# A change to a kernel

A Trainium2 kernel in Tile. Each change is traced through the code before it is run; then its result is given, and at the end why.

## The inputs

From the reference program:

~~~python
kernel_name = 'mk_adaln_attn_ffn_d1_seqx_r4_c226a1'
~~~

The reference program's inputs, by name, type and shape:

~~~text
x: float32 [8, 512, 256]
cond_1024: float32 [8, 256]
L0_cond_gate_w: float32 [768, 4]
L0_cond_gate_b: float32 [4]
L0_cond_time_w: float32 [256, 8]
L0_cond_time_b: float32 [8]
L0_cond_ew1: float32 [4, 256, 1024]
L0_cond_eb1: float32 [4, 1024]
L0_cond_ew2: float32 [4, 1024, 256]
L0_cond_eb2: float32 [4, 256]
L0_cond_sw1: float32 [256, 1024]
L0_cond_sb1: float32 [1024]
L0_cond_sw2: float32 [1024, 256]
L0_cond_sb2: float32 [256]
L0_attn_Wq: float32 [256, 512]
L0_attn_Wk: float32 [256, 512]
L0_attn_Wv: float32 [256, 512]
L0_attn_betas: float32 [1, 8, 1, 64]
L0_attn_Wo: float32 [512, 256]
L0_cond2_w_q: float32 [256, 256]
L0_cond2_b_q: float32 [256]
L0_cond2_w_k: float32 [256, 256]
L0_cond2_b_k: float32 [256]
L0_cond2_w_v: float32 [256, 256]
L0_cond2_b_v: float32 [256]
L0_cond2_w_o: float32 [256, 256]
L0_cond2_b_o: float32 [256]
L0_cond2_w_f1: float32 [256, 1024]
L0_cond2_b_f1: float32 [1024]
L0_cond2_w_f2: float32 [1024, 256]
L0_cond2_b_f2: float32 [256]
L0_cond2_w_ada: float32 [256, 1536]
L0_cond2_b_ada: float32 [1536]
L0_ffn_wqkv: float32 [2, 256, 1536]
L0_ffn_q_scale: float32 [2, 64]
L0_ffn_k_scale: float32 [2, 64]
L0_ffn_wo: float32 [2, 512, 256]
L0_ffn_ln_g: float32 [2, 256]
L0_ffn_ln_b: float32 [2, 256]
L0_ffn_w1: float32 [2, 256, 1364]
L0_ffn_b1: float32 [2, 1364]
L0_ffn_w2: float32 [2, 682, 256]
L0_ffn_b2: float32 [2, 256]
~~~

## The kernel

This version passes the check below. Parts that the changes do not touch are left out, as marked.

~~~python
import math
from contextlib import ExitStack
import numpy as np
import concourse.bass as bass
import concourse.tile as tile
from concourse import mybir
from concourse.masks import make_identity
from concourse._compat import with_exitstack
F32 = mybir.dt.float32
BF16 = mybir.dt.bfloat16
AF = mybir.ActivationFunctionType
ALU = mybir.AluOpType
AX = mybir.AxisListType
PSUM = bass.MemoryType.PSUM
P = 128
NB, SEQ, DIM = 8, 512, 256
NT = SEQ // P
NE, HID = 4, 1024
TOPK = 2
NFC = HID // P
HEAD, WRIST = SEQ // 3, 2 * (SEQ // 3)
AH, ADK, NSEG = 8, 64, 8
CH, CHD = 16, 16
LH, LDK = 8, 64
GHID = int(DIM * 4 * 2 / 3)
NGC = -(-GHID // P)
TAIL = GHID - (NGC - 1) * P
# ... lines 28 to 35 stand in the diff
BETA_RATIO = _beta(CHD / 2, 0.5) / _beta(DIM / 2, 0.5)
EPS = 1e-7
MAX_TANH = float(np.float32(1.0 - 1e-5))
MAX_LEN = math.atanh(MAX_TANH)
E_ROW = 4 * HID + NFC
C_BF1 = 0
C_LAYER = C_BF1 + NFC
LAYER_COLS = 4 + 2 * NGC
N_COLS = C_LAYER + 2 * LAYER_COLS
class Core:
    def __init__(self, tc):
        self.tc, self.nc = tc, tc.nc
    def mm(self, out, lhsT, rhs, start=True, stop=True):
        self.nc.tensor.matmul(out, lhsT=lhsT, rhs=rhs, start=start, stop=stop)
# ... lines 50 to 56 stand in the diff
        if not hold:
            live += [t for t in [next(tasks, None)] if t is not None]
        if not live:
            return
        said = [(t, next(t, StopIteration)) for t in live]
        live = [t for t, r in said if r is not StopIteration]
        hold = any(r is HOLD for _, r in said)
def persistent(k, pool):
    nc = k.nc
# ... lines 66 to 80 left out
def conditioning(k, A, gate):
    nc, tc = k.nc, k.tc
    k.pick = gate.tile([P, NB, TOPK, 4], F32, name="pick")
    k.erow = gate.tile([P, NB, TOPK], mybir.dt.int32, name="erow")
    k.w5T = gate.tile([NE + 1, NB], F32, name="w5T")
    with tc.tile_pool(name="c0", bufs=1, side="right") as p, tc.tile_pool(
        name="c0ps", bufs=1, space=PSUM
    ) as ps:
# ... lines 89 to 92 left out
        rows = p.tile([1, 3 * NE + 6 * DIM], F32, name="rows0")
# ... lines 94 to 96 left out
        for t, n in (
# ... lines 98 to 101 left out
            (rows, "rows0"),
# ... lines 103 to 115 left out
        for i in range(3):
# ... lines 117 to 120 left out
            k.mm(ada_ps, k.ones[:1, :NB], rows[:, 3 * NE :][:, sl], False, True)
# ... lines 122 to 142 left out
        k.mm(mod_ps[:, :NE], k.ones[:1, :NB], rows[:, :NE], False, True)
        for kc in range(2):
            k.mm(mod_ps[:, NE:], cT[:, 1, kc, :], tw[:, kc, :], kc == 0, False)
        k.mm(mod_ps[:, NE:], k.ones[:1, :NB], rows[:, NE : 3 * NE], False, True)
# ... lines 147 to 149 left out
        nc.vector.scalar_tensor_tensor(
            lg, mod[:, NE : 2 * NE], 1.0, mod[:, :NE], ALU.add, ALU.mult
# ... lines 152 to 155 left out
        sc = p.tile([NB, NE], F32, name="sc")
        nc.scalar.activation(sc, lg, AF.Exp, bias=st[:, 0:1])
        nc.vector.reduce_sum(st[:, 1:2], sc, AX.X)
        nc.vector.reciprocal(st[:, 2:3], st[:, 1:2])
        nc.vector.tensor_scalar_mul(sc, sc, st[:, 2:3])
        rank = p.tile([NB, NE], F32, name="rank")
        beat = p.tile([NB, NE], F32, name="beat")
        nc.vector.tensor_scalar(rank, sc, sc[:, 0:1], None, ALU.is_lt)
        for f in range(1, NE):
            nc.vector.tensor_scalar(beat, sc, sc[:, f : f + 1], None, ALU.is_lt)
            nc.vector.tensor_add(rank, rank, beat)
        for f in range(NE - 1):
            nc.vector.tensor_scalar(
                beat[:, f + 1 :], sc[:, f + 1 :], sc[:, f : f + 1], None, ALU.is_equal
# ... lines 170 to 173 left out
        nc.vector.tensor_scalar(beat, rank, float(TOPK), None, ALU.is_lt)
        nc.vector.tensor_mul(w5[:, :NE], beat, sc)
# ... lines 176 to 183 left out
        for j in range(TOPK):
            w, e = q[:, j, 2:3], q[:, j, 3:4]
            nc.vector.tensor_scalar(beat, rank, float(j), None, ALU.is_equal)
# ... lines 187 to 190 left out
            for i, off in ((0, 2.0), (1, 1.0)):
                nc.vector.tensor_scalar(
                    q[:, j, i : i + 1], e, off, w, ALU.not_equal, ALU.mult
# ... lines 194 to 205 left out
        nc.vector.tensor_scalar(
            k.erow, k.pick[:, :, :, 3], float(P), num[:, NE : NE + 1], ALU.mult, ALU.add
        )
def mixture(k, A, wS, pw, eb2, mask5):
    nc, tc = k.nc, k.tc
    with tc.tile_pool(name="a", bufs=2, side="right") as p, tc.tile_pool(
        name="aps", bufs=1, space=PSUM
    ) as ps:
        ones = p.tile([P, SEQ], F32, name="ones_row", bufs=1)
        nc.gpsimd.memset(ones, 1.0)
        for b in range(NB):
            wR = []
            for j in range(TOPK):
# ... lines 219 to 225 left out
                wR.append(w)
            wm = p.tile([P, TOPK, SEQ], F32, tag="wm", name="wm")
            for j in range(TOPK):
                for i, (lo, hi) in enumerate(((0, HEAD), (HEAD, WRIST), (WRIST, SEQ))):
# ... lines 230 to 232 left out
            xT = p.tile([P, 2, SEQ], F32, tag="xT", name="xT")
            for kc in range(2):
                tp = ps.tile([P, SEQ], F32, tag="tp", name="tp", bufs=1)
# ... lines 236 to 241 left out
            py = [ps.tile([P, SEQ], F32, tag="py", name="py", bufs=4) for _ in range(2)]
            todo = []
            def second(j, fc, hT):
                w2 = (wS if j < 0 else wR[j])[:, 2 * HID : 4 * HID]
                w2 = w2.rearrange("p (f d) -> p f d", f=NFC)
                for oc in range(2):
                    k.mm(
                        py[oc],
                        w2[:, fc, oc * P : (oc + 1) * P],
                        hT,
                        j < 0 and fc == 0,
                        False,
                    )
            for j in range(-1, TOPK):
                w = wS if j < 0 else wR[j]
                w1 = w[:, : 2 * HID].rearrange("p (c f) -> p c f", c=2)
                for fc in range(NFC):
                    ph = ps.tile([P, SEQ], F32, tag="ph", name="ph", bufs=3)
                    hT = p.tile([P, SEQ], F32, tag="hT", name="hT", bufs=4)
                    for kc in range(2):
                        k.mm(ph, w1[:, kc, fc * P : (fc + 1) * P], xT[:, kc, :], kc == 0, kc == 1)
                    nc.scalar.activation(
                        hT, ph, AF.Gelu_apprx_tanh, bias=w[:, 4 * HID + fc : 4 * HID + fc + 1]
# ... lines 265 to 267 left out
                    todo.append((j, fc, hT))
                    if len(todo) > 2:
                        second(*todo.pop(0))
            for t in todo:
                second(*t)
            m5 = p.tile([NE + 1, SEQ], F32, tag="m5", name="m5")
# ... lines 274 to 277 left out
def memory_attention(k, wB, betas):
# ... lines 279 to 284 left out
    with tc.tile_pool(name="b", bufs=2) as p, tc.tile_pool(
        name="bps", bufs=2, space=PSUM
    ) as ps:
        gate = p.tile([P, 2, AH * ADK], F32, name="gate", bufs=1)
        nc.scalar.activation(gate[:, 0, :], betas, AF.Sigmoid)
        nc.vector.tensor_scalar(gate[:, 1, :], gate[:, 0, :], -1.0, 1.0, ALU.mult, ALU.add)
# ... lines 291 to 295 left out
        pr = p.tile([P, AH, P], F32, name="pr", bufs=1)
        nc.gpsimd.memset(pr, 0.0)
# ... lines 298 to 306 left out
        def elu1(src, out):
            e = p.tile([P, SEQ], F32, tag="e", name="e")
            nc.scalar.activation(e, src, AF.Exp)
            nc.gpsimd.tensor_scalar_min(e, e, 1.0)
            nc.vector.scalar_tensor_tensor(out, src, 0.0, e, ALU.max, ALU.add)
        def project(b):
            qT = p.tile([P, np_, SEQ], F32, tag="qT", name="qT", bufs=1)
            kT = p.tile([P, np_, SEQ], F32, tag="kT", name="kT", bufs=1)
            sqT = p.tile([P, np_, SEQ], F32, tag="sqT", name="sqT", bufs=1)
# ... lines 316 to 326 left out
            for pair in range(np_):
                f = slice(pair * P, (pair + 1) * P)
                for w, dst in ((wk, kT), (wq, qT)):
# ... lines 330 to 332 left out
                    if w is wk:
                        skT = p.tile([P, SEQ], F32, tag="skT", name="skT")
                        elu1(pp, skT)
                        todo.append((pair, skT))
# ... lines 337 to 339 left out
                if pair:
                    flip(*todo.pop(0))
            for t in range(NT):
# ... lines 343 to 345 left out
                v2 = pp.rearrange("p (a h d) -> p a h d", a=np_, h=2)
                g2 = gate[:, 0, :].rearrange("p (a h d) -> p a h d", a=np_, h=2)
                for h in range(2):
                    nc.vector.tensor_mul(
                        vg[:, t, :, h * 65 : h * 65 + 64], v2[:, :, h, :], g2[:, :, h, :]
                    )
                nc.vector.tensor_mul(
                    v1[b % 2][:, t, :, :64],
                    pp.rearrange("p (h d) -> p h d", h=AH),
                    gate[:, 1, :].rearrange("p (h d) -> p h d", h=AH),
                )
                if t == 0:
                    flip(*todo.pop(0))
            for s in range(NSEG - 1):
# ... lines 360 to 367 left out
                for rows, o, i in ((slice(0, 64), 0, 0), (slice(64, P), 65, 64)):
                    nc.vector.tensor_add(
                        st[rows, s + 1, :, o : o + 65],
                        st[rows, s, :, o : o + 65],
                        inc[rows, :, i : i + 65],
                    )
            yield
        def attend(b, t):
            qT, kT, sqT = T[b]
            sc = big("sc").rearrange("p (h q) -> p h q", h=2)[:, :, : np_ * 64]
            sc = sc.rearrange("p h (a j) -> p h a j", a=np_)
            for half in range(2):
                s = slice(t * P + 64 * half, t * P + 64 * half + 64)
                for pair in range(np_):
                    for h in range(2):
                        r = slice(64 * h, 64 * h + 64)
                        k.mm(
                            sc[64 * half : 64 * half + 64, h, pair, :],
# ... lines 386 to 398 left out
            nc.vector.tensor_reduce(mx, sc, AX.X, ALU.max)
            sb = p.tile([P, 2, np_, 64], F32, tag="sb", name="sb")
            nc.vector.tensor_sub(sb, sc, mx.unsqueeze(3).to_broadcast([P, 2, np_, 64]))
            pt = pr.rearrange("p (a h) j -> p h a j", h=2)
# ... lines 403 to 419 left out
            for h in range(AH):
                k.tr(tp[:, h, :], pr[:, h, :])
# ... lines 422 to 424 left out
            dot = big("dot").rearrange("p (h j) -> p h j", h=AH)
            for h in range(AH):
                k.mm(dot[:, h, :65], prT[:, h, :], v1[b % 2][:, t, h, :])
            rl = p.tile([P, AH], F32, tag="rl", name="rl")
            nc.vector.reciprocal(rl, dot[:, :, 64])
            d = p.tile([P, AH, 64], F32, tag="d", name="d")
            nc.vector.tensor_mul(
                d, dot[:, :, :64], rl.unsqueeze(2).to_broadcast([P, AH, 64])
# ... lines 433 to 443 left out
            for c in range(4):
                k.mm(o, attT[:, c, :], wo[:, c, :], c == 0, c == 3)
            x = k.X[:, b * NT + t, :]
            nc.vector.tensor_add(x, x, o)
            nc.sync.dma_start(out=k.x1[b, t * P : (t + 1) * P, :], in_=x)
        def tasks():
            for b in range(NB):
                yield project(b)
# ... lines 452 to 464 stand in the diff
    def new(self, n, tag):
        bufs = 1 if n > 3 * NT and tag != "h2" else 2
        return self.pool.tile([P, n], F32, tag=f"{self.name}_{tag}{n}", name=tag, bufs=bufs)
    def inverse(self, n2, tag):
        nc, w = self.k.nc, n2.shape[1]
        c, r = self.new(w, f"{tag}c"), self.new(w, f"{tag}r")
        nc.vector.tensor_scalar_max(c, n2, EPS * EPS)
        if w <= NT:
# ... lines 473 to 479 stand in the diff
        n = self.new(n2.shape[1], f"{tag}n")
        self.k.nc.vector.tensor_mul(n, c, r)
        return n, r
    def shorten(self, n2, by=1.0, tag="sh"):
        _, r = yield from self.inverse(n2, tag)
        self.k.nc.vector.tensor_scalar(r, r, MAX_LEN * by, by, ALU.mult, ALU.min)
        return r
    def log(self, n2):
# ... lines 488 to 508 stand in the diff
    nc, tc = k.nc, k.tc
    D = DIM
    wqkv = wC[:, : 6 * D].rearrange("p (c f) -> p c f", c=2)
    wo = wC[:, 6 * D : 8 * D].rearrange("p (c f) -> p c f", c=2)
    w1 = wC[:, 8 * D : 16 * D].rearrange("p (c f) -> p c f", c=2)
    w2 = wC[:, 16 * D :].rearrange("p (c f) -> p c f", c=NFC)
    b_qkv, b_o, b_f2 = rows[:, : 3 * D], rows[:, 3 * D : 4 * D], rows[:, 4 * D :]
    nq = CH // 4
    with tc.tile_pool(name="c", bufs=1, side="right") as p, tc.tile_pool(
        name="csm", bufs=2, side="right"
    ) as sm, tc.tile_pool(name="cps", bufs=1, space=PSUM) as ps:
        qk_tok = [p.tile([P, 2, NT, 4, 32], F32, name=f"qk_tok{i}") for i in range(2)]
        v_aug = [p.tile([P, NT, 4, 32], F32, name=f"v_aug{i}") for i in range(4)]
        for i, t in enumerate(v_aug):
# ... lines 523 to 528 left out
        S, Q = {}, {}
        norms = {n: Norms(k, sm, n) for n in ("b", "m", "e0", "e1")}
        def bank(name):
            return ps.tile([P, 512], F32, tag="bank", name=name, bufs=7)
        def ada_rows(b, lo, n, tag):
            out = p.tile([P, n, D], F32, tag=tag, name=tag)
            nc.sync.dma_start(
                out=out.rearrange("p n d -> p (n d)"),
                in_=k.ada[b : b + 1, lo * D : (lo + n) * D].to_broadcast([P, n * D]),
# ... lines 538 to 545 stand in the diff
            mv = mv.rearrange("p (t c) -> p t c", t=NT)
            for t in range(NT):
                nc.vector.bn_stats(bn[:, t, :], xs[t])
                nc.vector.bn_aggr(mv[:, t, :], bn[:, t, :])
                if t == 1:
# ... lines 551 to 560 stand in the diff
            nc.vector.tensor_mul(a, a, var)
# ... lines 562 to 580 stand in the diff
            out = p.tile([P, 2, SEQ], F32, tag="vT", name="vT", bufs=2)
            for kc in range(2):
# ... lines 583 to 636 stand in the diff
                    nc.vector.scalar_tensor_tensor(
                        xs[t - 1], u[:, t - 1, :], cb[:, t - 1 : t], xs[t - 1],
                        ALU.mult, ALU.add,
                    )
                if t < NT:
                    nc.scalar.activation(xs[t], xs[t], AF.Copy, scale=e[:, t : t + 1])
                yield
        def tiles(b):
            return [k.X[:, b * NT + t, :] for t in range(NT)]
        def begin(b):
            nm = norms["b"]
            rows = ada_rows(b, 0, 2, "ada_a")
            v = p.tile([P, NT, D], F32, tag="v_b", name="v")
            v2, x2 = yield from modulated(nm, tiles(b), rows[:, 0, :], rows[:, 1, :], v)
            f = yield from nm.shorten(v2)
            vT = yield from flip(v)
            u = p.tile([P, NT, 3 * D], F32, tag="u_b", name="u", bufs=2)
            h2 = nm.new(NT * 48, "h2")
            sq = {}
            halves = [(t, lo, hi) for t in range(NT) for lo, hi in ((0, 512), (512, 768))]
            for i in range(len(halves) + 4):
                if i >= 4 and i % 2 == 0:
                    t = i // 2 - 2
                    nc.vector.reduce_sum(
                        h2[:, t * 48 : (t + 1) * 48],
                        sq.pop(t).rearrange("p (h d) -> p h d", d=CHD),
                        AX.X,
                    )
                if i >= 3 and i % 2 and i // 2 - 1 < NT:
                    t = i // 2 - 1
                    sq[t] = p.tile([P, 3 * D], F32, tag="sq", name="sq")
                    nc.scalar.activation(sq[t], u[:, t, :], AF.Square)
                if 1 <= i <= len(halves):
                    t, lo, hi = halves[i - 1]
                    nc.vector.scalar_tensor_tensor(
                        u[:, t, lo:hi], pp, f[:, t : t + 1], b_qkv[:, lo:hi], ALU.mult, ALU.add
                    )
                if i < len(halves):
                    t, lo, hi = halves[i]
# ... lines 676 to 682 stand in the diff
            c2 = nm.new(NT * 3, "c2")
            nc.vector.tensor_mul(c2, cf, cf)
            h3 = h2.rearrange("p (s h) -> p s h", h=CH)
            wide = lambda a: a.unsqueeze(2).to_broadcast([P, NT * 3, CH])
            nc.vector.tensor_mul(h3, h3, wide(c2))
            yield
            fh = yield from nm.shorten(h2)
            fh3 = fh.rearrange("p (s h) -> p s h", h=CH)
            nc.vector.tensor_mul(fh3, fh3, wide(cf))
            S[b] = dict(u=u, fh=fh, x2=x2)
        def heads(g):
            b, a = divmod(g, nq)
            u = S[b]["u"].rearrange("p t (i h d) -> p i t h d", i=3, d=CHD)
# ... lines 696 to 701 stand in the diff
                    dst[:, :, :, :CHD],
# ... lines 703 to 708 stand in the diff
            for i in range(3):
                if i:
                    dst = p.tile([P, SEQ], F32, tag="qk"[i - 1] + "T", name="qkT", bufs=2)
                    nc.scalar.copy(dst, tps.pop(0))
                    Q[g].append(dst)
                if i < 2:
                    tps.append(bank("qkT"))
                    for t in range(NT):
                        k.tr(
# ... lines 718 to 724 stand in the diff
                for h in range(4):
                    k.mm(
                        oT[32 * h : 32 * h + 32, :],
                        v_aug[g % 4][:, jt, h, :],
                        pts[h // 2][:, h % 2, :],
                        jt == 0,
# ... lines 731 to 739 stand in the diff
                b, a = divmod(g, nq)
                tp = bank("oTok")
# ... lines 742 to 748 stand in the diff
                    S[b]["o"] = p.tile([P, NT, D], F32, tag="o", name="o", bufs=2)
                o = S[b]["o"][:, :, 4 * a * CHD : 4 * (a + 1) * CHD]
                nc.vector.tensor_mul(
                    o.rearrange("p t (h d) -> p t h d", h=4),
                    tp[:, :, :, :CHD],
# ... lines 754 to 760 stand in the diff
                for jt in range(NT):
                    pts, ss = [], []
                    for h in range(4):
                        s = bank("s")
                        r = slice(32 * h, 32 * h + CHD)
                        k.mm(s, kT[r, jt * P : (jt + 1) * P], qT[r, :])
                        ss.append(s)
                    for h in range(4):
                        if h % 2 == 0:
                            pts.append(p.tile([P, 2, SEQ], F32, tag="pt", name="pt", bufs=4))
# ... lines 771 to 774 left out
                    pend.append((g, jt, pts, oT))
                    if len(pend) > 1:
                        values(*pend.pop(0))
                    yield
            values(*pend.pop(0))
            yield
        def middle(b):
            nm, o, x2, xs = norms["m"], S[b]["o"], S[b]["x2"], tiles(b)
            gate = ada_rows(b, 2, 1, "ada_m")[:, 0, :]
            h2 = nm.new(NT * CH, "oh2")
            for t in range(NT + 1):
                if t:
                    nc.vector.reduce_sum(
                        h2[:, (t - 1) * CH : t * CH],
                        sq.rearrange("p (h d) -> p h d", d=CHD),
# ... lines 790 to 796 stand in the diff
            nc.vector.tensor_mul(h2, h2, w)
            nc.vector.tensor_mul(h2, h2, w)
            o2 = nm.new(NT, "o2")
            nc.vector.reduce_sum(o2, h2.rearrange("p (t h) -> p t h", h=CH), AX.X)
            f = yield from nm.shorten(o2)
            w3 = w.rearrange("p (t h) -> p t h", h=CH)
            nc.vector.tensor_mul(w3, w3, f.unsqueeze(2).to_broadcast([P, NT, CH]))
            for i in range(2):
# ... lines 805 to 808 left out
                eng.tensor_mul(o3, o3, w2c.unsqueeze(2).to_broadcast([P, 2 * CH, CHD]))
            yield
            oT = yield from flip(o)
            acc = [nm.new(NT, f"j_{i}") for i in ("u2", "a2", "xa")]
            pps = {}
            def project():
                for t in range(NT):
                    pps[t] = bank("wo")[:, :D]
# ... lines 817 to 824 stand in the diff
            for _ in sums(xs, o, gate, acc, evict, lambda t: t in pps):
                next(pr, None)
                yield
            yield from joined(nm, xs, x2, o, acc)
            waiting.append(b)
        def end(b):
            nm, xs = norms[f"e{b % 2}"], tiles(b)
            rows = ada_rows(b, 3, 2, "ada_e")
            v = p.tile([P, NT, D], F32, tag="v_e", name="v", bufs=2)
            v2, x2 = yield from modulated(nm, xs, rows[:, 0, :], rows[:, 1, :], v)
            f = yield from nm.shorten(v2)
            for t in range(NT):
                nc.scalar.activation(v[:, t, :], v[:, t, :], AF.Copy, scale=f[:, t : t + 1])
            yield
# ... lines 839 to 865 stand in the diff
                    for fc in range(NFC):
                        k.mm(
                            pp, uT[:, fc, t * P : (t + 1) * P], w2[:, fc, :], fc == 0, fc == NFC - 1
                        )
                        if fc == NFC // 2 - 1:
                            yield
# ... lines 872 to 893 stand in the diff
                yield
# ... lines 895 to 918 stand in the diff
    np_ = LH // 2
    I, D = LH * LDK, DIM
    nt = 2 * NB * NT
    with tc.tile_pool(name="d", bufs=1) as p, tc.tile_pool(
        name="dsm", bufs=2
    ) as sm, tc.tile_pool(name="dps", bufs=1, space=PSUM) as ps:
        win32 = p.tile([P, 2 * P], F32, tag="scl", name="win32")
        nc.gpsimd.dma_start(out=win32, in_=A["cst_win"])
# ... lines 927 to 931 left out
        W, S = {}, {}
# ... lines 933 to 937 left out
        def load_attention(l):
            wqkv = p.tile([P, 2, 3 * I], F32, tag="wqkv", name="wqkv", bufs=2)
            nc.sync.dma_start(out=wqkv, in_=A["w_qkv"][l].rearrange("p (c f) -> p c f", c=2))
            wo = p.tile([P, 4, D], F32, tag="wo", name="wo", bufs=2)
            nc.scalar.dma_start(
                out=wo, in_=A["w_d"][l][:, : 4 * D].rearrange("p (c f) -> p c f", c=4)
# ... lines 944 to 952 left out
        def load_ffn(l):
            w1 = p.tile([P, 2, W1_COLS], F32, tag="w1", name="w1")
            w2 = p.tile([P, NGC, D], F32, tag="w2", name="w2w")
            m = 4 * D + 2 * W1_COLS
            nc.sync.dma_start(
                out=w1, in_=A["w_d"][l][:, 4 * D : m].rearrange("p (c f) -> p c f", c=2)
# ... lines 959 to 962 left out
            b2 = p.tile([P, D], F32, tag="b2", name="b2", bufs=2)
            nc.gpsimd.dma_start(out=b2, in_=A["rows_d"][l].to_broadcast([P, D]))
            W["w1", l], W["w2", l], W["b2", l] = w1, w2, b2
        def project(m):
# ... lines 967 to 969 left out
            if t == 0:
                hT = p.tile([P, 2, SEQ + 2], F32, tag="hT", name="hT", bufs=2)
                nc.gpsimd.memset(hT[:, 1, 0:1], 0.0)
                S["hT"] = hT
                S["kT", n] = p.tile([P, np_, SEQ], F32, tag="kT", name="kT", bufs=2)
# ... lines 975 to 985 left out
            for i, o in enumerate((*pqk, pv)):
# ... lines 987 to 996 left out
            heads = lambda a: a.rearrange("p (s h d) -> p s h d", s=2, h=LH)
# ... lines 998 to 1002 left out
            t1, t2, sq = tmp("t1"), tmp("t2"), tmp("sq")
            for i in range(2):
                cs = slice(i * I, (i + 1) * I)
                nc.scalar.copy(qk[:, cs], pqk[i])
                nc.vector.tensor_mul(
                    heads(t1)[:, i],
# ... lines 1009 to 1011 left out
            x, y2 = heads(qk), heads(t2)
            nc.gpsimd.tensor_mul(y2[:, :, :, :h], x[:, :, :, h:], tab(1, 0, h))
            nc.gpsimd.tensor_mul(y2[:, :, :, h:], x[:, :, :, :h], tab(1, h, LDK))
            for i in range(2):
                cs = slice(i * I, (i + 1) * I)
                nc.scalar.activation(sq[:, cs], qk[:, cs], AF.Square)
            nc.scalar.copy(v[:, :, :LDK], pv.rearrange("p (h d) -> p h d", h=LH))
            ss = sm.tile([P, 2 * LH], F32, tag="ss", name="ss")
            nc.vector.reduce_sum(ss, sq.rearrange("p (h d) -> p h d", d=LDK), AX.X)
            nc.vector.tensor_scalar_max(ss, ss, 1e-24)
            rn = sm.tile([P, 2 * LH], F32, tag="rn", name="rn", bufs=4)
            rsqrt(nc, ss, rn, sm.tile([P, 2 * LH], F32, tag="rt", name="rt"))
# ... lines 1024 to 1038 left out
        def attend(m):
# ... lines 1040 to 1044 left out
            pr = p.tile([P, np_, 2, nw * P], F32, tag="pr", name="pr")
            nmx = sm.tile([P, np_, 2], F32, tag="nmx", name="nmx")
            for half in range(2):
                sc = [
                    bank("sc").rearrange("p (a j) -> p a j", a=2)[:, :, : nw * P]
                    for _ in range(2)
                ]
                for h in range(2):
                    k.mm(sc[h], identb, win[:, :, (2 - nw) * P :], True, False)
                for a in range(2):
                    pair = 2 * half + a
                    for h in range(2):
                        r = slice(64 * h, 64 * h + 64)
                        k.mm(
                            sc[h][:, a, :],
# ... lines 1060 to 1065 left out
                for h in range(2):
                    nc.vector.tensor_reduce(nmx[:, pairs, h], sc[h], AX.X, ALU.max, negate=True)
# ... lines 1068 to 1072 left out
                for h in range(2):
                    for a in range(2):
                        pair = 2 * half + a
                        i = 2 * pair + h
                        nc.scalar.activation(
                            pr[:, pair, h, :],
                            sc[h][:, a, :],
# ... lines 1080 to 1085 left out
            flat = pr.rearrange("p a h j -> p (a h j)")
# ... lines 1087 to 1096 left out
            po = [
                bank("o")[:, : 4 * (LDK + 1)].rearrange("p (h d) -> p h d", h=4) for _ in range(2)
# ... lines 1099 to 1118 left out
            oT = p.tile([P, 4, P], F32, tag="oT", name="oT")
            for c in range(4):
                k.tr(tp[:, c * P : (c + 1) * P], o[:, c * P : (c + 1) * P])
            nc.vector.tensor_copy(oT, tp.rearrange("p (c t) -> p c t", c=4))
            yield
            pp = bank("wo")[:, :D]
            for c in range(4):
                k.mm(pp, oT[:, c, :], wo[:, c, :], c == 0, c == 3)
            y = k.X[:, b * NT : (b + 1) * NT, :]
            nc.vector.tensor_add(y[:, t, :], y[:, t, :], pp)
            if t == 0:
                h = S["h", n] = p.tile([P, NT, D], F32, tag="h", name="h", bufs=2)
# ... lines 1131 to 1135 left out
        def ffn(n):
# ... lines 1137 to 1141 left out
            if l == 1:
                x1 = p.tile([P, NT, D], F32, tag="x1", name="x1")
# ... lines 1144 to 1156 left out
            for t in range(NT):
                for o, i in ((h[:, t, :P], y[:, t, :P]), (h[:, t, P:], h[:, t, P:])):
                    nc.vector.tensor_scalar(
                        o, i, mv[:, t, 0:1], rs[:, 1, t : t + 1], ALU.subtract, ALU.mult
                    )
            hT = p.tile([P, 2, SEQ], F32, tag="hnT", name="hnT")
            for kc in range(2):
# ... lines 1164 to 1166 left out
                nc.vector.tensor_scalar(
                    hT[:, kc, :], tp, cols(kc), cols(2 + kc), ALU.mult, ALU.add
# ... lines 1169 to 1171 left out
            g = p.tile([P, NGC, SEQ], F32, tag="g", name="g")
            def gated(pa, pg, c, rows, grows):
                gl = p.tile([P, SEQ], F32, tag="gl", name="gl", bufs=2)
                r = slice(0, rows)
                nc.scalar.activation(gl[r], pg, AF.Gelu, bias=cols(4 + NGC + c, grows))
                nc.vector.scalar_tensor_tensor(
                    g[r, c, :], pa, cols(4 + c, r), gl[r], ALU.add, ALU.mult
# ... lines 1179 to 1193 left out
            for t in range(NT):
                pp = bank("w2")[:, :D]
# ... lines 1196 to 1212 left out
        def advance(fs):
            fs[:] = [f for f in fs if next(f, StopIteration) is not StopIteration]
        for m in range(-ahead, nt + 9):
            if 0 <= m < nt:
                attends.append(attend(m))
            advance(attends)
            if m + ahead < nt:
                projects.append(project(m + ahead))
            advance(projects)
            n, t = divmod(m - 7, NT)
            if t == 0 and 0 <= n < 2 * NB:
                ffns.append(ffn(n))
# ... lines 1225 to 1230 left out
def stack_kernel(ctx: ExitStack, tc: tile.TileContext, A, out: bass.AP):
# ... lines 1232 to 1235 left out
    k.x1 = dram.tile([NB, SEQ, DIM], F32, name="x1d")
    persistent(k, ctx.enter_context(tc.tile_pool(name="keep", bufs=1)))
    load_x(k, A)
    with tc.tile_pool(name="gate", bufs=1) as gate, tc.tile_pool(name="cc", bufs=1) as cc:
        k.ccT = cc.tile([P, NB, 2, SEQ], F32, name="ccT")
        with tc.tile_pool(name="wb", bufs=1) as pb:
            with tc.tile_pool(name="wa", bufs=1, side="right") as pa:
                wS = pa.tile([P, E_ROW], F32, name="wS")
                eb2 = pa.tile([NE + 1, DIM], F32, name="eb2")
                mask5 = pa.tile([NE + 1, SEQ], F32, name="mask5")
                for i, (lo, hi) in enumerate(((0, 2 * HID), (2 * HID, E_ROW))):
                    eng = nc.scalar if i % 2 else nc.sync
                    eng.dma_start(out=wS[:, lo:hi], in_=A["w_s"][:, lo:hi])
                conditioning(k, A, gate)
# ... lines 1250 to 1253 left out
                nc.sync.dma_start(out=wB, in_=A["w_b"])
                nc.gpsimd.dma_start(out=betas, in_=A["betas"].to_broadcast([P, AH * ADK]))
                mixture(k, A, wS, pa, eb2, mask5)
            memory_attention(k, wB, betas)
    with tc.tile_pool(name="wc", bufs=1) as pc:
        wC = pc.tile([P, 24 * DIM], F32, name="wC")
        rows = pc.tile([P, 5 * DIM], F32, name="rows_c")
        nc.gpsimd.dma_start(out=rows, in_=A["rows_c"].to_broadcast([P, 5 * DIM]))
        for i, (lo, hi) in enumerate(((0, 6), (6, 8), (8, 16), (16, 24))):
# ... lines 1263 to 1269 stand in the diff
    c = -(-r // P)
    out = np.zeros((c * P, n), w.dtype)
    out[:r] = w
    return out.reshape(c, P, n).transpose(1, 0, 2).reshape(P, c * n)
def _col(v):
    return _rows(v[:, None])
def _shape_constants():
    f32 = np.float32
    c = {}
    tok = np.arange(SEQ)
    hp = (tok < HEAD) | (tok >= WRIST)
    wp = tok >= HEAD
    g = np.stack([np.full(SEQ, 1 / SEQ), hp / hp.sum(), wp / wp.sum()], -1).astype(f32)
    c["cst_gsum"] = g.reshape(NT, P, 3).transpose(1, 0, 2)
    m = np.ones((NE + 1, SEQ), f32)
# ... lines 1285 to 1293 left out
    sc = ((half + 0.4 * LDK) / (1.4 * LDK)) ** ((t - SEQ // 2) / (P // 2))
    dup = lambda a: np.concatenate([a, a], -1)
    neg = lambda a: np.concatenate([-a, a], -1)
    rot = np.stack(
        [
            np.stack([8.0 * dup(np.cos(fr) * sc), dup(np.cos(fr) / sc)], 1),
            np.stack([8.0 * neg(np.sin(fr) * sc), neg(np.sin(fr) / sc)], 1),
# ... lines 1301 to 1307 left out
def _pack(I):
    f = lambda p, n: I[f"L0_{p}_{n}"]
# ... lines 1310 to 1324 left out
    qkv = lambda s: [f("cond2", f"{s}_{n}") for n in "qkv"]
# ... lines 1326 to 1330 left out
    d["rows_c"] = np.concatenate(qkv("b") + [f("cond2", "b_o"), f("cond2", "b_f2")])[None]
    nl = 2
    def gate(w):
# ... lines 1334 to 1337 left out
    d["w_d"] = np.stack(
        [
            np.concatenate(
                [_rows(f("ffn", "wo")[l]), _rows(gate(f("ffn", "w1")[l])), _rows(f("ffn", "w2")[l])],
# ... lines 1342 to 1364 left out
def kernel(**inputs):
    import concourse.bacc as bacc
    from concourse.bass_utils import run_bass_kernel_spmd
    nc = bacc.Bacc("TRN2", target_bir_lowering=False, num_devices=1)
    arrays, A = {}, {}
    for n, a in _pack({n: np.asarray(v) for n, v in inputs.items()}).items():
        arrays[f"in_{n}_dram"] = a
        A[n] = nc.dram_tensor(
# ... lines 1373 to 1379 stand in the diff
~~~

## The check

Each version is built for the chip and then run in the instruction-level simulator with its race detector on. The run must end, and the outputs must be finite and agree with the reference within bounds. A version can fail by a data race, a semaphore race, a deadlock, NaN or inf, wrong values, a read of memory that it has not written, or a refusal by the build. The simulator fills memory that was never written with NaN and refuses most reads of bytes that still belong to an earlier tile. Tile gives a tile its slot at its first write; tiles of one tag take their slots in the order in which the code first writes them, while other ready work may be reordered; a deadlock over slots is found when the kernel is built. The race detector takes semaphore waits and drains, with what follows from them, as order. Queue order serves between TensorE's matmuls and transposes, except in the row-tile case below; on another engine it does not order a compute instruction's write after an earlier compute instruction's read, whatever the distance. It also counts as data races, when nothing orders them, two engines on one PSUM bank and 32-partition quadrant, reads included; two matmuls from different row tiles of one tiling mode into one bank and quadrant; and two Pool instructions in which different Q7 cores both read or both write the same 16 partitions, the cores being counted from each operand's start partition. A wait on an engine's compute instruction covers its earlier compute instructions. Most reads of SBUF or PSUM bytes last written under another tensor's name are refused, padding included.

## Change 1, to the kernel above

~~~diff
--- before.py
+++ after.py
@@ -28,8 +28,8 @@
 GATE_AT = 64
 W1_COLS = 2 * (NGC - 1) * P + GATE_AT + TAIL
 NEG = -1e30
-BEGIN_AHEAD = 36
-HEADS_AHEAD = 5
+BEGIN_AHEAD = 43
+HEADS_AHEAD = 9
 END_AT = 3
 def _beta(a, b):
     return math.exp(math.lgamma(a) + math.lgamma(b) - math.lgamma(a + b))
@@ -50,7 +50,7 @@
     def tr(self, out, in_):
         n = in_.shape[0]
         self.nc.tensor.transpose(out, in_, self.ident[:n, :n])
-HOLD = "hold"
+HOLD, URGENT, BULK = "hold", "urgent", "bulk"
 def pipeline(tasks):
     tasks, live, hold = iter(tasks), [], False
     while True:
@@ -452,13 +452,26 @@
                 for t in range(NT):
                     yield attend(b, t)
         pipeline(tasks())
-def rsqrt(nc, x, y, t):
+def rsqrt_steps(nc, x, y, t):
     bits = lambda a: a.bitcast(mybir.dt.int32)
     nc.vector.tensor_scalar(bits(y), bits(x), -0.5, float(0x5F3759DF), ALU.mult, ALU.add)
-    for _ in range(3):
+    for i in range(3):
+        if i:
+            yield
         nc.vector.tensor_mul(t, x, y)
         nc.vector.scalar_tensor_tensor(t, t, -0.5, y, ALU.mult, ALU.mult)
         nc.vector.scalar_tensor_tensor(y, t, 1.5, y, ALU.add, ALU.mult)
+def rsqrt(nc, x, y, t):
+    for _ in rsqrt_steps(nc, x, y, t):
+        pass
+def returned(gen):
+    while True:
+        try:
+            next(gen)
+        except StopIteration as end:
+            yield end.value
+            return
+        yield None
 class Norms:
     def __init__(self, k, pool, name):
         self.k, self.pool, self.name = k, pool, name
@@ -473,7 +486,7 @@
             nc.gpsimd.tensor_tensor(r, c, self.k.mhalf.to_broadcast([P, w]), ALU.pow)
             yield
         else:
-            rsqrt(nc, c, r, self.new(w, f"{tag}t"))
+            yield from rsqrt_steps(nc, c, r, self.new(w, f"{tag}t"))
         return c, r
     def length(self, n2, tag):
         c, r = yield from self.inverse(n2, tag)
@@ -488,21 +501,23 @@
         nc, w = self.k.nc, n2.shape[1]
         n, r = yield from self.length(n2, "lg")
         y, y2, a, b, m, s = (self.new(w, f"log{i}") for i in range(6))
+        stt = nc.vector.scalar_tensor_tensor
         nc.vector.tensor_scalar_min(y, n, MAX_TANH)
         nc.scalar.activation(a, y, AF.Ln, bias=1.0, scale=1.0)
         nc.scalar.activation(b, y, AF.Ln, bias=1.0, scale=-1.0)
         nc.vector.tensor_mul(y2, y, y)
-        nc.vector.tensor_scalar(s, y2, 1.0 / 11, 1.0 / 9, ALU.mult, ALU.add)
-        for d in (7, 5, 3, 1):
-            nc.vector.tensor_mul(s, s, y2)
-            nc.vector.tensor_scalar_add(s, s, 1.0 / d)
-        nc.vector.tensor_mul(s, s, y)
         nc.vector.tensor_scalar(m, y, 0.2, None, ALU.is_lt)
+        nc.vector.tensor_scalar_mul(s, y2, 1.0 / 11)
+        stt(s, s, 1.0 / 9, y2, ALU.add, ALU.mult)
+        yield
+        for d in (7, 5, 3):
+            stt(s, s, 1.0 / d, y2, ALU.add, ALU.mult)
+        stt(s, s, 1.0, y, ALU.add, ALU.mult)
         yield
         nc.vector.tensor_sub(a, a, b)
-        nc.vector.scalar_tensor_tensor(s, a, -0.5, s, ALU.mult, ALU.add)
+        stt(s, a, -0.5, s, ALU.mult, ALU.add)
         nc.vector.tensor_mul(s, s, m)
-        nc.vector.scalar_tensor_tensor(s, a, 0.5, s, ALU.mult, ALU.add)
+        stt(s, a, 0.5, s, ALU.mult, ALU.add)
         nc.vector.tensor_mul(s, s, r)
         return s
 def hyperbolic(k, wC, rows):
@@ -538,8 +553,13 @@
             )
             return out
         def square_sum(src, out):
-            junk = p.tile([P, D], F32, tag="junk", name="junk", bufs=2)
+            junk = p.tile([P, D], F32, tag="junk", name="junk")
             nc.scalar.activation(junk, src, AF.Square, accum_out=out)
+        def dot(a, b, out):
+            junk = p.tile([P, D], F32, tag="junkv", name="junkv")
+            nc.vector.scalar_tensor_tensor(
+                junk, a, 1.0, b, ALU.mult, ALU.mult, accum_out=out
+            )
         def modulated(nm, xs, sh, sc, v):
             bn, mv = nm.new(NT * 6, "bn"), nm.new(NT * 2, "mv")
             bn = bn.rearrange("p (t c) -> p t c", t=NT)
@@ -551,10 +571,16 @@
                     yield
             mean, var = mv[:, :, 0], mv[:, :, 1]
             x2 = sm.tile([P, NT], F32, tag=f"{nm.name}_x2", name="x2", bufs=4)
-            nc.vector.tensor_mul(x2, mean, mean)
-            nc.vector.tensor_add(x2, x2, var)
-            nc.vector.tensor_scalar_mul(x2, x2, float(D))
-            g = yield from nm.log(x2)
+            stt = nc.vector.scalar_tensor_tensor
+            stt(x2, mean, float(D), mean, ALU.mult, ALU.mult)
+            stt(x2, var, float(D), x2, ALU.mult, ALU.add)
+            g = None
+            for i, g in enumerate(returned(nm.log(x2))):
+                if i == 2:
+                    for t in range(2):
+                        stt(v[:, t, :], xs[t], mean[:, t : t + 1], sc, ALU.subtract, ALU.mult)
+                if g is None:
+                    yield
             a = nm.new(NT, "ln_a")
             r = nm.new(NT, "ln_r")
             nc.vector.tensor_mul(a, g, g)
@@ -562,19 +588,16 @@
             nc.vector.tensor_scalar_add(a, a, 1e-6)
             nc.gpsimd.tensor_tensor(r, a, k.mhalf.to_broadcast([P, NT]), ALU.pow)
             yield
+            for t in range(2, NT):
+                stt(v[:, t, :], xs[t], mean[:, t : t + 1], sc, ALU.subtract, ALU.mult)
+            yield
             nc.vector.tensor_mul(r, r, g)
             v2 = nm.new(NT, "v2")
-            for t in range(NT + 3):
-                if t >= 3:
-                    square_sum(v[:, t - 3, :], v2[:, t - 3 : t - 2])
-                if 1 <= t <= NT:
-                    nc.gpsimd.tensor_mul(v[:, t - 1, :], v[:, t - 1, :], sc)
-                    nc.gpsimd.tensor_add(v[:, t - 1, :], v[:, t - 1, :], sh)
+            for t in range(NT + 1):
+                if t:
+                    square_sum(v[:, t - 1, :], v2[:, t - 1 : t])
                 if t < NT:
-                    nc.vector.tensor_scalar(
-                        v[:, t, :], xs[t], mean[:, t : t + 1], r[:, t : t + 1],
-                        ALU.subtract, ALU.mult,
-                    )
+                    stt(v[:, t, :], v[:, t, :], r[:, t : t + 1], sh, ALU.mult, ALU.add)
                 yield
             return v2, x2
         def flip(src):
@@ -583,54 +606,60 @@
                 tp = bank("flip")
                 for t in range(NT):
                     k.tr(tp[:, t * P : (t + 1) * P], src[:, t, kc * P : (kc + 1) * P])
-                yield
+                yield URGENT
                 nc.vector.tensor_copy(out[:, kc, :], tp)
             return out
         def sums(xs, u, gate, acc, evict, ready):
             u2, a2, xa = acc
-            for t in range(NT + 2):
-                if t < NT:
-                    while not ready(t):
-                        yield
-                    evict(t)
+            made, left = {}, [NT]
+            def rest():
+                for t in range(NT + 1):
+                    while t < NT and t not in made:
+                        yield BULK
+                    yield BULK
+                    if t:
+                        i = t - 1
+                        dot(u[:, i, :], u[:, i, :], a2[:, i : i + 1])
+                        dot(u[:, i, :], xs[i], xa[:, i : i + 1])
+                        left[0] -= 1
+                    if t < NT:
+                        nc.gpsimd.tensor_mul(u[:, t, :], made[t], gate)
+                        square_sum(made[t], u2[:, t : t + 1])
+            start(rest())
+            for t in range(NT):
+                while not ready(t):
+                    yield URGENT
+                out = p.tile([P, D], F32, tag="u1", name="u1", bufs=3)
+                evict(t, out)
+                made[t] = out
+                yield URGENT
+            while left[0]:
                 yield
-                if t >= 2:
-                    i = t - 2
-                    square_sum(u[:, i, :], a2[:, i : i + 1])
-                    junk = p.tile([P, D], F32, tag="junkv", name="junkv")
-                    nc.vector.scalar_tensor_tensor(
-                        junk, u[:, i, :], 1.0, xs[i], ALU.mult, ALU.mult,
-                        accum_out=xa[:, i : i + 1],
-                    )
-                if 1 <= t <= NT:
-                    i = t - 1
-                    square_sum(u[:, i, :], u2[:, i : i + 1])
-                    nc.gpsimd.tensor_mul(u[:, i, :], u[:, i, :], gate)
-            yield
         def joined(nm, xs, x2, u, acc):
             u2, a2, xa = acc
+            mul, stt = nc.vector.tensor_mul, nc.vector.scalar_tensor_tensor
             f = yield from nm.shorten(u2)
             n3, s, e, cb = (nm.new(NT, f"j_{i}") for i in ("n3", "s", "e", "cb"))
-            nc.vector.tensor_mul(n3, f, f)
-            nc.vector.tensor_mul(n3, n3, a2)
+            mul(n3, f, f)
+            mul(n3, n3, a2)
             n, r = yield from nm.length(n3, "j_l")
             nc.scalar.activation(s, n, AF.Tanh)
-            yield
-            nc.vector.tensor_mul(s, s, r)
-            nc.vector.tensor_mul(s, s, f)
-            nc.vector.tensor_mul(n3, s, s)
-            nc.vector.tensor_mul(n3, n3, a2)
-            nc.vector.tensor_mul(xa, xa, s)
-            nc.vector.tensor_scalar(e, xa, 2.0, 1.0, ALU.mult, ALU.add)
+            mul(f, r, f)
             nc.vector.tensor_scalar(cb, x2, -1.0, 1.0, ALU.mult, ALU.add)
-            nc.vector.tensor_mul(cb, cb, s)
-            nc.vector.tensor_mul(s, x2, n3)
-            nc.vector.tensor_add(s, s, e)
+            yield
+            mul(s, s, f)
+            mul(n3, s, s)
+            mul(n3, n3, a2)
+            stt(e, xa, 2.0, s, ALU.mult, ALU.mult)
+            mul(cb, cb, s)
+            mul(s, x2, n3)
+            yield
+            stt(s, s, 1.0, e, ALU.add, ALU.add)
             nc.vector.tensor_scalar_max(s, s, EPS)
             nc.vector.reciprocal(s, s)
-            nc.vector.tensor_mul(cb, cb, s)
-            nc.vector.tensor_add(e, e, n3)
-            nc.vector.tensor_mul(e, e, s)
+            stt(e, e, 1.0, n3, ALU.add, ALU.add)
+            mul(cb, cb, s)
+            mul(e, e, s)
             yield
             for t in range(NT + 1):
                 if t:
@@ -676,7 +705,7 @@
                     pp = bank("qkv")[:, : hi - lo]
                     for kc in range(2):
                         k.mm(pp, vT[:, kc, t * P : (t + 1) * P], wqkv[:, kc, lo:hi], kc == 0, kc == 1)
-                yield
+                yield URGENT
             u2 = nm.new(NT * 3, "u2")
             nc.vector.reduce_sum(u2, h2.rearrange("p (s h) -> p s h", h=CH), AX.X)
             cf = yield from nm.shorten(u2, BETA_RATIO)
@@ -696,6 +725,7 @@
             fac = S[b]["fh"].rearrange("p (t i h) -> p i t h", t=NT, i=3)
             hs = slice(4 * a, 4 * a + 4)
             tok, aug = qk_tok[g % 2], v_aug[g % 4]
+            yield BULK
             for i, eng in enumerate((nc.vector, nc.gpsimd, nc.gpsimd)):
                 dst = aug if i == 2 else tok[:, i]
                 eng.tensor_mul(
@@ -703,6 +733,7 @@
                     u[:, i, :, hs, :],
                     fac[:, i, :, hs].unsqueeze(3).to_broadcast([P, NT, 4, CHD]),
                 )
+            yield
             yield
             Q[g] = []
             tps = []
@@ -718,7 +749,7 @@
                             tps[-1][:, t * P : (t + 1) * P],
                             tok[:, i, t, :, :].rearrange("p h d -> p (h d)"),
                         )
-                yield
+                yield URGENT
         def attention():
             pend = []
             def values(g, jt, pts, oT):
@@ -731,9 +762,9 @@
                         jt == NT - 1,
                     )
                 if jt == NT - 1:
-                    live.insert(0, finish(g, oT))
+                    start(finish(g, oT))
             def finish(g, oT):
-                yield
+                yield URGENT
                 oS = p.tile([P, SEQ], F32, tag="oS", name="oS", bufs=2)
                 nc.vector.tensor_copy(oS, oT)
                 yield
@@ -742,7 +773,7 @@
                 for t in range(NT):
                     k.tr(tp[:, t * P : (t + 1) * P], oS[:, t * P : (t + 1) * P])
                 tp = tp.rearrange("p (t h d) -> p t h d", t=NT, h=4)
-                yield
+                yield URGENT
                 rl = sm.tile([P, NT, 4], F32, tag="rl", name="rl")
                 nc.vector.reciprocal(rl, tp[:, :, :, CHD])
                 if a == 0:
@@ -754,7 +785,7 @@
                     rl.unsqueeze(3).to_broadcast([P, NT, 4, CHD]),
                 )
                 if a == nq - 1:
-                    live.append(middle(b))
+                    start(middle(b))
             for g in range(NB * nq):
                 qT, kT = Q.pop(g)
                 oT = ps.tile([P, SEQ], F32, tag="oT", name="oT")
@@ -790,7 +821,7 @@
                         AX.X,
                     )
                 if t < NT:
-                    sq = p.tile([P, D], F32, tag="sqm", name="sqm", bufs=2)
+                    sq = p.tile([P, D], F32, tag="sqm", name="sqm")
                     nc.scalar.activation(sq, o[:, t, :], AF.Square)
                 yield
             w = yield from nm.shorten(h2, 1.0 / BETA_RATIO)
@@ -817,8 +848,8 @@
                     for kc in range(2):
                         k.mm(pps[t], oT[:, kc, t * P : (t + 1) * P], wo[:, kc, :], kc == 0, kc == 1)
                     yield
-            def evict(t):
-                nc.vector.tensor_add(o[:, t, :], pps[t], b_o)
+            def evict(t, out):
+                nc.vector.tensor_add(out, pps[t], b_o)
             pr = project()
             next(pr)
             yield
@@ -839,27 +870,32 @@
             vT = yield from flip(v)
             uT = p.tile([P, NFC, SEQ], F32, tag="uT", name="uT")
             sq = p.tile([P, SEQ], F32, tag="sqs", name="sqs")
-            pps, sqs, f2 = {}, {}, {}
+            pps, sqs, f2, made, summed = {}, {}, {}, [], []
             acc = [nm.new(NT, f"j_{i}") for i in ("u2", "a2", "xa")]
             def f1():
-                for fc in range(NFC + 2):
-                    if fc >= 2:
-                        if fc > 2:
-                            nc.gpsimd.tensor_add(sq, sq, sqs.pop(fc - 2))
-                    if 1 <= fc <= NFC:
+                for fc in range(NFC + 1):
+                    if fc:
                         i = fc - 1
                         bias = k.cols[:, C_BF1 + i : C_BF1 + i + 1]
                         nc.vector.tensor_scalar(uT[:, i, :], pps.pop(i), bias, None, ALU.add)
+                        made.append(i)
                     if fc < NFC:
                         pp = pps[fc] = bank("f1")
                         for kc in range(2):
                             k.mm(pp, w1[:, kc, fc * P : (fc + 1) * P], vT[:, kc, :], kc == 0, kc == 1)
-                    yield
-                    if 1 <= fc <= NFC:
-                        i = fc - 1
+                    yield URGENT
+            def squares():
+                for i in range(NFC + 1):
+                    while i < NFC and i not in made:
+                        yield BULK
+                    yield BULK
+                    if i > 1:
+                        nc.gpsimd.tensor_add(sq, sq, sqs.pop(i - 1))
+                    if i < NFC:
                         if i:
-                            sqs[i] = p.tile([P, SEQ], F32, tag="sq1", name="sq1", bufs=3)
+                            sqs[i] = p.tile([P, SEQ], F32, tag="sq1", name="sq1", bufs=2)
                         nc.scalar.activation(sqs[i] if i else sq, uT[:, i, :], AF.Square)
+                summed.append(True)
             def project():
                 for t in range(NT):
                     pp = bank("f2")[:, :D]
@@ -872,22 +908,24 @@
                     f2[t] = pp
                     yield
             gate = ada_rows(b, 5, 1, "ada_g")[:, 0, :]
+            start(squares())
             yield from f1()
             pr = project()
-            next(pr)
-            yield
+            while not summed:
+                next(pr)
+                yield
             n_ps = bank("u_len")[:, :NT]
             for t in range(NT):
                 k.mm(n_ps[:, t : t + 1], sq[:, t * P : (t + 1) * P], ones)
             next(pr)
-            yield
+            yield URGENT
             n2 = nm.new(NT, "f1_2")
             nc.vector.tensor_copy(n2, n_ps)
             next(pr)
             f = yield from nm.shorten(n2)
-            def evict(t):
+            def evict(t, out):
                 nc.vector.scalar_tensor_tensor(
-                    v[:, t, :], f2[t], f[:, t : t + 1], b_f2, ALU.mult, ALU.add
+                    out, f2[t], f[:, t : t + 1], b_f2, ALU.mult, ALU.add
                 )
             for _ in sums(xs, v, gate, acc, evict, lambda t: t in f2):
                 next(pr, None)
@@ -895,24 +933,26 @@
             yield from joined(nm, xs, x2, v, acc)
         n = 8 * nq
         live, waiting = [], []
+        def start(f):
+            live.append([f, None])
         def advance():
-            for f in list(live):
-                if next(f, HOLD) is HOLD:
-                    live.remove(f)
+            for s in sorted(live, key=lambda s: (URGENT, None, BULK).index(s[1])):
+                s[1] = next(s[0], HOLD)
+            live[:] = [s for s in live if s[1] is not HOLD]
         steps = attention()
         for i in range(-BEGIN_AHEAD, NB * n + 2):
             if i >= 0:
                 next(steps, None)
             if (i + BEGIN_AHEAD) % n == 0 and i + BEGIN_AHEAD < NB * n:
-                live.append(begin((i + BEGIN_AHEAD) // n))
+                start(begin((i + BEGIN_AHEAD) // n))
             if (i + HEADS_AHEAD) % 8 == 0 and 0 <= i + HEADS_AHEAD < NB * n:
-                live.append(heads((i + HEADS_AHEAD) // 8))
+                start(heads((i + HEADS_AHEAD) // 8))
             if waiting and (i % n == END_AT or i > (NB - 1) * n):
-                live.append(end(waiting.pop(0)))
+                start(end(waiting.pop(0)))
             advance()
         while live or waiting:
             if waiting:
-                live.append(end(waiting.pop(0)))
+                start(end(waiting.pop(0)))
             advance()
 def windowed(k, A, out):
     nc, tc = k.nc, k.tc
@@ -1263,7 +1303,8 @@
             eng = nc.scalar if i % 2 else nc.sync
             sl = slice(lo * DIM, hi * DIM)
             eng.dma_start(out=wC[:, sl], in_=A["w_c"][:, sl])
-        hyperbolic(k, wC, rows)
+        with tc.manual_schedule():
+            hyperbolic(k, wC, rows)
     windowed(k, A, out)
 def _rows(w):
     r, n = w.shape
@@ -1373,7 +1414,7 @@
             f"in_{n}_dram", a.shape, mybir.dt.from_np(a.dtype), kind="ExternalInput"
         ).ap()
     out = nc.dram_tensor("out_0_dram", (NB, SEQ, DIM), F32, kind="ExternalOutput").ap()
-    with tile.TileContext(nc, schedule_with_timeline_sim=True) as tc:
+    with tile.TileContext(nc) as tc:
         stack_kernel(tc, A, out)
     r = run_bass_kernel_spmd(nc, [arrays], core_ids=[0])
     return r.results[0]["out_0_dram"]
~~~

### Trace

1. The diff in order.
- Constants: BEGIN_AHEAD is 43 and HEADS_AHEAD is 9.
- HOLD gains URGENT and BULK.
- `rsqrt` becomes a generator, and `returned` is added.
- `inverse` yields for wide inputs, and `log` uses fused ops.
- `junk` drops to one slot, and `dot` writes `junkv`.
- `modulated` computes `v` in two fused passes.
- `sums` gets a background task `rest` and tag `u1` (3 slots).
- `joined` is fused.
- `heads` gains two yields.
- `live` entries become pairs, sorted by urgency.
- `sqm` drops to 1 slot and `sq1` to 2. `squares` runs apart from `f1`.
- `hyperbolic` runs under `tc.manual_schedule()`, and `schedule_with_timeline_sim` goes.

2. Does `begin(b)` finish before `heads(4b)` reads `S[b]`? Its yields:
- `modulated`: 1 (bn), 3 (log), 1, 1 and 5, so 11.
- `shorten(v2)`: 1. `flip`: 2. The loop `len(halves) + 4`: 12.
- `shorten(u2)` (width 12): 2. One plain yield. `shorten(h2)` (width 192): 2.

The sum is 31. It starts at i = 32b-43 and sets `S[b]` at 32b-12. `heads(4b)` first runs at 32b-9, so the key exists.

3. Is `fh` overwritten too early? Its tag `b_shr192` has one slot. The last multiply, in `heads(4b+3)`, is at i = 32b+24-8 = 32b+16. `begin(b+1)` starts at 32b-11 and writes its 192-wide `r` 29 ticks on, at 32b+18. The reads are emitted two ticks earlier. `u_b` has two slots and is wider still in margin.

4. `heads(g)`: the BULK yield is at 8g-9, the multiplies at 8g-8, banks at 8g-6 and 8g-5, and the last copy at 8g-4. Attention takes 8 ticks a group, as `n = 8 * nq` implies, and pops `Q[g]` at 8g. `v_aug[g % 4]` is rewritten at 8g+24, after its last read at 8g+9. `qT` of g+2 is written at 8g+11, after the last scores of g at 8g+6. These close.

5. `oT` has one PSUM slot. `finish(g)` starts at 8g+9 and yields URGENT; it copies `oT` at 8g+10. The first `values(g+1, 0)` comes at 8g+11. The copy precedes the new first write.

6. `sums` in `middle`: `finish(4b+3)` starts it during tick 32b+36, and it first runs at 32b+37, phase 5. It makes `made[0..3]` at phases 17 to 20. `rest` runs last in a tick: at 19 it reads `made[0]`, at 20 `dot(0)` and `made[1]`, and at 23 `dot(3)`. The fourth `u1` at 20 finds the first already read. In `end`, the `u1` writes are at phases 31, 32, 33 and 35, with `made[0]` read at 33. The two users do not overlap. `flip(o)` and `flip(v)` have read their tiles before `rest` overwrites them.

7. `middle` leaves `sums` at phase 24, needs five more yields before its update loop and five in it, and appends to `waiting` at phase 34, that is 2 of the next window. END_AT is 3, so `end` starts on the next tick.

8. `vT` has two slots and three users. Begin uses it through phase 10, middle from 15 through 19, end from 17 through 25. At most two are live. `pt` holds two pairs, four tiles in four slots, since `values` runs right after the second pair. `sqm` is reduced before the next write; `sq1` is added before the next allocation.

9. Banks: seven slots under tag `bank`. An even tick allocates four `s` banks before the exponent lines, so three others may be held without waiting. After odd phases:
- 3: begin 1, heads 1, finish 1.
- 27: end 1, heads 1, finish 1.
- 29: end holds `f2[0]`, the next `f2` bank and `u_len`, three.
- 19: `middle` holds `pps[3]`, `end` holds an `f1` bank, heads 1, finish 1, four.

At phase 20 the fourth `s` thus has no slot already released in text order. Can that wait close a cycle? The fourth `s` matmul sits on the TensorE queue. The releasing reads include `nc.vector` ops in `finish` and the exponent of the first `s`. Each of these depends only on earlier TensorE instructions, and the ScalarE and VectorE instructions ahead of them were emitted earlier still; the `nc.scalar.copy` in `heads` is emitted behind the exponent of the fourth `s` and cannot free its slot. The Trainium skill's architecture page says each engine has its own instruction stream and meets the others through semaphores. So the queues themselves contain no cycle. Only a manual mode that allocates strictly in text order would refuse; the printed lines do not show that rule.

10. Arithmetic. `log`: s = y²/11, then (s+1/9)y², through 1/7, 1/5, 1/3, then (s+1)y, the same series. `joined`: e = 2·xa·s, then s = x2·n3+1+e and e = e+1+n3, as before; `mul(cb, cb, s)` precedes the overwrite of `s`. `modulated`: (x-mean)·sc, then ·r+sh, where `r` already includes `g`. `returned` yields None three times and then the value, so tiles 0 and 1 are written at i == 2 and 2 and 3 later. Every column of `v2`, `u2`, `a2` and `xa` is written.

11. Legality. The new fused ops run on VectorE with SBUF operands, or with one PSUM input in the two `evict` functions. The PSUM skill page allows at most one PSUM tensor input, and that holds. The GpSimd ops touch SBUF only. Space grows by three 1 KiB `u1` slots and one-slot savings nearly cancel it.

12. `squares`: started at phase 18, it squares chunk i at 20+i and sets `summed` at 28. `end` loops `next(pr)` at 27 and 28, leaves at 29, and reads a complete `sq`. `project` has eight yields, so the bare `next(pr)` calls do not exhaust it. Each `f2[t]` is present before its evict through `ready`.

13. Forecast: values, order and slots close. The riskiest new access is the fourth score bank at phase 20, closed by its releasing reads lying on other queues with earlier inputs only; a slot deadlock at build is the main remaining risk.

Verdict before the run: it passes the check (chance of passing: 64 in 100).

### Result

The version passed the check. It also gave the right result on a Trainium2 chip.

## Why change 1 passed

A near version deadlocked:

~~~text
DeadlockException: Deadlock detected!
Tile ada_a_7225 (needed by I-7226, InstDMACopy from kernel.py::550) is waiting for a slot of tag 'ada_a' (without tag= or offset=, a tile's tag is its name) of pool 'c' (bufs=1); all of that tag's slots are held by ada_a_6568.
Tile shr_6508 (needed by I-6511, InstTensorScalarPtr from kernel.py::457) is waiting for a slot of tag 'b_shr192' of pool 'csm' (bufs=1); all of that tag's slots are held by shr_6101.
If the tiles on a line above must be live at the same time, raise bufs= for their tag or give some of them another tag.
  line 1418, in kernel: with tile.TileContext(nc) as tc:
~~~

From that version to this one:

~~~diff
--- before.py
+++ after.py
@@ -30,5 +30,5 @@
 NEG = -1e30
 BEGIN_AHEAD = 43
-HEADS_AHEAD = 7
+HEADS_AHEAD = 9
 END_AT = 3
 def _beta(a, b):
@@ -1304,6 +1304,5 @@
             sl = slice(lo * DIM, hi * DIM)
             eng.dma_start(out=wC[:, sl], in_=A["w_c"][:, sl])
-        from concourse.mybir import EngineType as EN
-        with tc.manual_schedule(engines=None):
+        with tc.manual_schedule():
             hyperbolic(k, wC, rows)
     windowed(k, A, out)
~~~

The tight place is tag `b_shr192`, which `new` gives one slot (192 is above 3·NT and the tag is not `h2`). `S[b]["fh"]` lives there until the multiplies of `heads(4b+3)`. `begin(b+1)` starts at i = 32b-11 and, after 29 yields, first writes its next `shr` through `rsqrt_steps` at 32b+18.

`HEADS_AHEAD = 9` starts `heads(g)` at 8g-9. Its multiplies follow the `yield BULK` at 8g-8, which is 32b+16 for g = 4b+3. The last reads of the old tile are emitted two ticks before the new write.

With 7 the multiplies fall at 32b+18, the same tick. `advance` sorts by the last yield: `begin` stands at None, `heads` at BULK, so the new write comes first. The write and the first multiply are both `nc.vector` instructions, so in emitted order the write waits for a read queued behind it. The message shows this pair: `shr_6508`, at the first rsqrt instruction, waits on `shr_6101`. The `ada_a_7225` line likely follows from the stalled `begin`. The other differing lines drop an unused import and `engines=None`; what that argument does is not printed, and that it plays no part is inferred from the message and the tick count.

The rule, from the code and the message: with one slot under a manual schedule that orders the engine of the new first write, every read of the old tile on that engine must be emitted before that write. The pass on the chip is reported.

The trace in hindsight. Step 3 decided it: it places the last read at 32b+16 and the write at 32b+18, and the near version removes exactly those two ticks. Step 11 is false: "one-slot savings nearly cancel it". The three `u1` slots add 3 KiB; `junk` and `sqm` save 1 KiB each and `sq1` 2 KiB, so 4 KiB is saved and space falls by 1 KiB. Step 1 is loose: the generator is `rsqrt_steps`, and `rsqrt` stays a plain function that runs it to its end. Step 13 names the fourth score bank as riskiest; the near run broke at the slot of step 3 instead. Steps 4, 5 and 9 rest on left-out exponent lines for the two ticks per `jt` and the score reads. The pass settles the open doubt of step 9: the build does not refuse this kernel over its banks.

To carry over. When interleaved generators are emitted in a manual order, compute the tick of the last read and of the next first write for each one-slot tag. If the ticks are equal, let the sort order within the tick decide which is emitted first.
